# A change to a kernel

A Trainium2 kernel in raw Bass. Each change is traced through the code before it is run; then its result is given, and at the end why.

## The inputs

From the reference program:

~~~python
kernel_name = 'mk_gnn_resnorm_d1_gnn_r8_3e2c7a'
_drawn_inputs = setup_inputs
def setup_inputs(seed: int=0):
    np.random.seed(seed)
    _w = jnp.asarray
    def _rec_inputs():
        import jax
        import jax.numpy as jnp
        _gk = jax.random.key(seed)
        x = -0.000202 + 1 * jax.random.normal(jax.random.fold_in(_gk, 1), (12500, 128), jnp.float32)
        _s = jax.random.randint(jax.random.fold_in(_gk, 2), (200000,), 0, 12500, jnp.int32)
        _d = jax.random.randint(jax.random.fold_in(_gk, 3), (200000,), 0, 12500, jnp.int32)
        _loop = jnp.arange(12500, dtype=jnp.int32)
        src = jnp.concatenate([_s, _d, _loop])
        dst = jnp.concatenate([_d, _s, _loop])
        _o = jnp.argsort(dst, stable=True)
        src = src[_o]
        dst = dst[_o]
        return (x, src, dst)
    x, src, dst = _rec_inputs()
    def _L0_gnn_setup():
        import jax, jax.numpy as jnp
        import numpy as np
        N_NODES = 6250
        N_EDGES = 100000
        DIM = 128
        ATTN_DIM = 64
        key = jax.random.key(seed)
        ks = jax.random.split(key, 8)
        X = jax.random.normal(ks[0], (N_NODES, DIM), dtype=jnp.float32)
        edge_index = jax.random.randint(ks[1], (2, N_EDGES), 0, N_NODES, dtype=jnp.int64)
        s = 1.0 / np.sqrt(DIM)
        sa = 1.0 / np.sqrt(ATTN_DIM)
        Wq = jax.random.uniform(ks[2], (DIM, ATTN_DIM), jnp.float32, -s, s)
        Wk = jax.random.uniform(ks[3], (DIM, ATTN_DIM), jnp.float32, -s, s)
        Wphi = jax.random.uniform(ks[4], (ATTN_DIM,), jnp.float32, -sa, sa)
        Wy_w = jax.random.uniform(ks[5], (DIM, DIM), jnp.float32, -s, s)
        Wy_b = jax.random.uniform(ks[6], (DIM,), jnp.float32, -s, s)
        We = jax.random.uniform(ks[7], (ATTN_DIM, DIM), jnp.float32, -sa, sa)
        return {'X': X, 'edge_index': edge_index, 'Wq': Wq, 'Wk': Wk, 'Wphi': Wphi, 'Wy_w': Wy_w, 'Wy_b': Wy_b, 'We': We}
    _L0_gnn_all = _L0_gnn_setup()
    _L0_gnn_in = {k: v for k, v in _L0_gnn_all.items() if k in ('Wq', 'Wk', 'Wphi', 'Wy_w', 'Wy_b', 'We')}
    del _L0_gnn_all
    return {'x': x, 'src': src, 'dst': dst, 'L0_gnn_Wq': _L0_gnn_in['Wq'], 'L0_gnn_Wk': _L0_gnn_in['Wk'], 'L0_gnn_Wphi': _L0_gnn_in['Wphi'], 'L0_gnn_Wy_w': _L0_gnn_in['Wy_w'], 'L0_gnn_Wy_b': _L0_gnn_in['Wy_b'], 'L0_gnn_We': _L0_gnn_in['We']}
def setup_inputs(seed=0):
    import zlib
    import numpy as np
    out = dict(_drawn_inputs(seed))
    spreads = {}
    factors = {}
    for name, (base, spread) in spreads.items():
        noise = np.random.default_rng([zlib.crc32(name.encode()), seed]).standard_normal(out[name].shape)
        drawn = base * np.exp(spread * noise) if base else spread * noise
        out[name] = jnp.asarray(drawn.astype(out[name].dtype))
    for name, factor in factors.items():
        out[name] = (out[name] * factor).astype(out[name].dtype)
    return out
~~~

## The kernel

This version passes the check below. Parts that the changes do not touch are left out, as marked.

~~~python
import concourse.bass as bass
from concourse import mybir
from contextlib import ExitStack
PARTS = 128
UNIT = 8
PAIR = 2
UNITS_PER_PAIR = PAIR * PARTS // UNIT
UNITS_PER_ROW = PARTS // UNIT
CHUNK = 16
PAIRS_PER_CHUNK = CHUNK // PAIR
LOOSE_BOUND = 30.0
FAR = 65536.0
SKIP = float(1 << 21)
class Counter:
    def __init__(self, sem):
        self.sem, self.value = sem, 0
    def add(self, by):
        self.value += by
        return (self, self.value)
class Queue:
    def __init__(self):
        self.items, self.reached = [], {}
    def put(self, build, waits=(), done=None, by=1):
        need = []
        for counter, value in waits:
            if self.reached.get(counter, 0) < value:
                self.reached[counter] = value
                need.append((counter.sem, value))
        self.items.append((need, build, done.sem if done else None, by))
        return done.add(by) if done else None
    def run(self, engine):
        for need, build, sem, by in self.items:
            for s, value in need:
                engine.wait_ge(s, value)
            made = build(engine) if build else None
            if sem is not None:
                made.then_inc(sem, by)
        self.items = []
def gnn_program(nc, x, src, dst, Wq, Wk, Wphi, Wy_w, Wy_b, We, out):
    f32, i32, u32 = mybir.dt.float32, mybir.dt.int32, mybir.dt.uint32
    bf16, f16 = mybir.dt.bfloat16, mybir.dt.float16
    ALU, ACT, AX = mybir.AluOpType, mybir.ActivationFunctionType, mybir.AxisListType
    N, D = x.shape
    E = src.shape[0]
    A = Wq.shape[1]
    NB = -(-N // PARTS)
    LAST = N - (NB - 1) * PARTS
    NT = -(-E // PARTS)
    EW = E // PARTS
    EREST = E - EW * PARTS
    ROW = A + D
    SUMS = D + A + 1
    SLOT = ROW + A + 1
    TPG = min(NT, (PARTS * PARTS - NB * (UNIT - 1)) // PARTS)
    NG = -(-NT // TPG)
# ... lines 56 to 58 left out
    NP = -(-max_pairs // PAIRS_PER_CHUNK) * PAIRS_PER_CHUNK
    NTS = NP * PAIR
    LU = NTS * UNITS_PER_ROW
    MAPC = 16
    assert NP <= PARTS * MAPC and N + 1 < 1 << 14 and NB * (UNIT - 1) < PARTS * PARTS // 2
    HC = 30
    PB = 512 // NB
    GB = 4
    table = nc.dram_tensor("table", (N + 1, ROW), f32).ap()
    slist = nc.dram_tensor("sorted_list", (LU, UNIT), i32).ap()
    ctx = ExitStack()
    with ctx:
        def scope():
            return ExitStack()
        def sb(where, name, shape, dt):
            return where.enter_context(nc.sbuf_tensor(name, shape, dt))
        def sem(name):
            return Counter(ctx.enter_context(nc.semaphore(name)))
        bank = [ctx.enter_context(nc.psum_tensor(f"bank{i}", [PARTS, 512], f32)) for i in range(8)]
        row1 = sb(ctx, "row_1_to_128", [PARTS, PARTS], f32)
        part = sb(ctx, "partition_number", [PARTS, 1], f32)
        row1c = sb(ctx, "row_1_to_128_chunk", [PARTS, PARTS, CHUNK], bf16)
        identf = sb(ctx, "identity_f32", [PARTS, PARTS], f32)
        identb = sb(ctx, "identity_bf16", [PARTS, PARTS], bf16)
        before = sb(ctx, "before", [PARTS, PARTS], bf16)
        before_far = sb(ctx, "before_far", [PARTS, PARTS], bf16)
        ones = sb(ctx, "ones", [PARTS, PARTS], bf16)
        onesf = sb(ctx, "ones_f32", [1, PARTS], f32)
        pick = sb(ctx, "pick", [PARTS, 2 * TPG], bf16)
        wkq = sb(ctx, "wk_wq", [D, 2 * A], f32)
        wy = sb(ctx, "wy", [D, D], f32)
        web = sb(ctx, "we_bias", [A + 1, D], f32)
        phi = sb(ctx, "phi", [PARTS, A], f32)
        row0 = sb(ctx, "table_row_0", [1, ROW], f32)
        stat = sb(ctx, "stat", [PARTS, 8], f32)
        BOUND, NSHIFT, RMAX, GMAX, EPS9, TMP = (stat[:, i:i + 1] for i in range(6))
        passes = sb(ctx, "passes", [1, 1], i32)
        used = sb(ctx, "pairs_used", [1, 1], i32)
        q3 = sb(ctx, "q_parts", [PARTS, NB * 3 * A], bf16)
        bmap = sb(ctx, "pair_blocks", [PARTS, 2, MAPC], i32)
        Q = {k: Queue() for k in ("sync", "gpsimd", "vector", "scalar", "tensor")}
        SP, PO, VE, AC, PE = (Q[k] for k in ("sync", "gpsimd", "vector", "scalar", "tensor"))
        po, ve, ac, pe = sem("pool_done"), sem("vector_done"), sem("scalar_done"), sem("tensor_done")
        fence_sems = {k: sem(f"fence_{k}") for k in Q}
        def V(build, *waits):
            return VE.put(build, [(ve, ve.value), *waits] if ve.value else waits, ve)
        def fence():
            for k, q in Q.items():
                q.put(lambda e: e.drain(), (), fence_sems[k])
            for k, q in Q.items():
                q.put(None, [(c, c.value) for j, c in fence_sems.items() if j != k])
        ld = sem("weights_loaded")
        for dst_ap, src_ap in ((wkq[:, 0:A], Wk), (wkq[:, A:2 * A], Wq), (wy[:, :], Wy_w),
                               (web[0:A, :], We), (web[A:A + 1, :], Wy_b.rearrange("(a n) -> a n", a=1)),
                               (phi[:, :], Wphi.rearrange("(a n) -> a n", a=1).to_broadcast([PARTS, A]))):
            loaded = SP.put(lambda e, d=dst_ap, s=src_ap: e.dma_start(d, s), (), ld, 16)
        tabx = sem("table_x_written")
        AC.put(lambda e: e.dma_start(table[1:N + 1, A:ROW], x), (), tabx, 16)
        PO.put(lambda e: e.iota(row1[:, :], [[1, PARTS]], base=1, channel_multiplier=0,
                                allow_small_or_imprecise_dtypes=True), (), po)
        PO.put(lambda e: e.iota(part[:, :], [[0, 1]], base=1, channel_multiplier=1,
                                allow_small_or_imprecise_dtypes=True), (), po)
        iotas = PO.put(lambda e: e.iota(row1c[:, :, :], [[1, PARTS], [0, CHUNK]], base=1, channel_multiplier=0,
                                        allow_small_or_imprecise_dtypes=True), (), po)
        V(lambda e: e.tensor_scalar(identf[:, :], row1[:, :], part[:, :], None, ALU.is_equal), iotas)
        V(lambda e: e.tensor_scalar(identb[:, :], row1[:, :], part[:, :], None, ALU.is_equal))
        V(lambda e: e.tensor_scalar(before[:, :], row1[:, :], part[:, :], None, ALU.is_gt))
        V(lambda e: e.scalar_tensor_tensor(before_far[:, :], identf[:, :], FAR, before[:, :], ALU.mult, ALU.add))
        V(lambda e: e.memset(ones[:, :], 1.0))
        V(lambda e: e.memset(onesf[:, :], 1.0))
        V(lambda e: e.memset(pick[:, :], 0.0))
        V(lambda e: e.memset(pick[:, TPG - 1:TPG], 1.0))
        V(lambda e: e.tensor_reduce(BOUND, phi[:, :], AX.X, ALU.add, apply_absolute_value=True), loaded)
        V(lambda e: e.tensor_scalar(NSHIFT, BOUND, -1.0, None, ALU.mult))
        V(lambda e: e.tensor_scalar(passes[:, :], BOUND[0:1, :], LOOSE_BOUND, 1.0, ALU.is_ge, ALU.add))
        consts = (ve, ve.value)
        V(lambda e: e.memset(row0[:, :], 0.0))
        V(lambda e: e.tensor_scalar(row0[:, 0:A], phi[0:1, :], 0.0, 60.0, ALU.is_lt, ALU.mult))
        row0_made = V(lambda e: e.tensor_scalar(row0[:, 0:A], row0[:, 0:A], -30.0, None, ALU.add))
        tab0 = sem("table_row_0_written")
        SP.put(lambda e: e.dma_start(table[0:1, :], row0[:, :]), (row0_made,), tab0, 16)
        sort, early = scope(), scope()
        blk = sb(sort, "edge_block", [PARTS, NT], bf16)
        rec_hi = sb(sort, "record_high", [PARTS, NT], f16)
        rec_lo = sb(sort, "record_low", [PARTS, NT], f32)
        rowbc = sb(sort, "row_0_to_nb_chunk", [PARTS, NB, HC], bf16)
        sortd = sb(sort, "sorted_groups", [PARTS, NG, PARTS], i32)
        dest = sb(sort, "unit_destinations", [PARTS, NG * UNITS_PER_ROW], i32)
        counts = sb(sort, "tile_block_counts", [PARTS, NG, NB], bf16)
        base = sb(sort, "base_parts", [PARTS, 2, NG, NB], bf16)
        units = sb(sort, "run_units", [PARTS, NG, NB], f16)
        starts = sb(sort, "run_starts", [PARTS, NG, NB + 1], f16)
        srcs = sb(early, "src_edges", [PARTS, NT], i32)
        dsts = sb(early, "dst_edges", [PARTS, NT], i32)
        HR = 3
        hot0 = sb(early, "block_onehots_to_count", [PARTS, HR, NB, HC], bf16)
        xin = sb(early, "x_in", [PARTS, 2, GB, D], f32)
        xT = sb(early, "xT", [PARTS, 2, GB * PARTS], f32)
        kst = sb(early, "k_and_q", [PARTS, 2, GB, 2 * A], f32)
        rest = sb(early, "q_rest", [PARTS, GB, A], f32)
        ZU = max(z for z in range(1, 65) if LU // PARTS % z == 0)
        zeros = sb(early, "zero_units", [PARTS, ZU * UNIT], i32)
        some = lambda *w: [z for z in w if z is not None]
        def spread(col, n, m):
            return col.rearrange("p (a m) -> p a m", a=1).to_broadcast([PARTS, n, m])
        zeroed = PO.put(lambda e: e.memset(zeros[:, :], 0), (), po)
        lz = sem("list_zeroed")
        AC.put(lambda e: e.dma_start(slist.rearrange("(p r a) u -> p r (a u)", p=PARTS, a=ZU), spread(zeros[:, :], LU // PARTS // ZU, ZU * UNIT)),
               (zeroed,), lz, 16)
        el = sem("edges_loaded")
        MANY = 1 << 20
        pads = None
        if EREST:
            VE.put(lambda e: e.memset(srcs[:, EW:NT], MANY), (), ve)
            pads = VE.put(lambda e: e.memset(dsts[:, EW:NT], 0), (), ve)
        for t_, a_ in ((srcs, src), (dsts, dst)):
            SP.put(lambda e, t_=t_, a_=a_: e.dma_start(t_[:, 0:EW], a_[0:EW * PARTS].rearrange("(p c) -> p c", p=PARTS)), (), el, 16)
            if EREST:
                SP.put(lambda e, t_=t_, a_=a_: e.dma_start(t_[0:EREST, EW:NT], a_[EW * PARTS:E].rearrange("(p c) -> p c", c=1)), (pads,), el, 16)
        rows = PO.put(lambda e: e.iota(rowbc[:, :, :], [[1, NB], [0, HC]], base=0, channel_multiplier=0,
                                       allow_small_or_imprecise_dtypes=True), (), po)
        S_ = srcs[:, :]
        D_ = dsts[:, :]
        tmp = sortd[:, :, :].rearrange("p g e -> p (g e)")[:, 0:NT]
        V(lambda e: e.tensor_scalar(tmp, S_, 7, None, ALU.logical_shift_right), (el, el.value))
        V(lambda e: e.tensor_copy(blk[:, :], tmp))
        V(lambda e: e.tensor_scalar(S_, S_, PARTS - 1, None, ALU.bitwise_and))
        V(lambda e: e.scalar_tensor_tensor(D_, D_, 256.0, S_, ALU.mult, ALU.add))
        V(lambda e: e.tensor_scalar(D_, D_, 257.0, None, ALU.add))
        V(lambda e: e.tensor_scalar(tmp, D_, 11, None, ALU.logical_shift_right))
        V(lambda e: e.tensor_copy(rec_hi[:, :], tmp))
        V(lambda e: e.tensor_scalar(D_, D_, 2047, None, ALU.bitwise_and))
        V(lambda e: e.tensor_copy(rec_lo[:, :], D_))
        V(lambda e: e.memset(starts[:, :, 0:1], 0.0))
        edges_split = ve.value
        COUNT = [bank[4], bank[5]]
        count_free = [None] * 2
        hot0_n, hot0_free = [0], [None] * HR
        def count(g):
            C, T = COUNT[g % 2], g_tiles[g]
            for c0 in range(0, T, HC):
                k, m = hot0_n[0] % HR, min(HC, T - c0)
                hot0_n[0] += 1
                made = VE.put(lambda e, k=k, m=m, a=g * TPG + c0: e.tensor_tensor(
                    hot0[:, k, :, 0:m], spread(blk[:, a:a + m], NB, m), rowbc[:, :, 0:m], ALU.is_equal),
                    some(hot0_free[k], rows, (ve, edges_split)), ve)
                for t in range(c0, c0 + m):
                    hot0_free[k] = PE.put(lambda e, t=t, k=k, c0=c0: e.matmul(
                        C[0:TPG, 0:NB], pick[:, TPG - 1 - t:2 * TPG - 1 - t], hot0[:, k, :, t - c0],
                        start=t == 0, stop=t == T - 1), some(made, count_free[g % 2]), pe)
            count_free[g % 2] = AC.put(lambda e: e.activation(counts[0:TPG, g, :], C[0:TPG, 0:NB], ACT.Copy), (hot0_free[k],), ac)
        xl = [sem(f"x_loaded_{i}") for i in range(2)]
        ks = [sem(f"k_stored_{i}") for i in range(2)]
        q3v = q3[:, :].rearrange("p (b s f) -> p b s f", s=3, f=A)
        NQ = -(-NB // GB)
        n_ = {}
        def q_split(i):
            b0 = i * GB
            n = min(GB, NB - b0)
            return i % 2, b0, n, n if b0 + n < NB or LAST == PARTS else n - 1
        def node_load(i):
            s, b0, n, whole = q_split(i)
            waits = some(n_.get(("turn", i - 2)))
            if whole < n:
                waits = [VE.put(lambda e: e.memset(xin[:, s, whole, :], 0.0), waits, ve)]
            if whole:
                n_["load", i] = SP.put(lambda e: e.dma_start(
                    xin[:, s, 0:whole, :], x[b0 * PARTS:(b0 + whole) * PARTS, :].rearrange("(b p) d -> p b d", p=PARTS)),
                    waits, xl[s], 16)
            if whole < n:
                n_["load", i] = SP.put(lambda e: e.dma_start(xin[0:LAST, s, whole, :], x[(NB - 1) * PARTS:N, :]), waits, xl[s], 16)
        def node_turn(i):
            s, b0, n, whole = q_split(i)
            X = bank[s]
            for j in range(n):
                n_["turn", i] = PE.put(lambda e, j=j: e.transpose(X[:, j * PARTS:(j + 1) * PARTS], xin[:, s, j, :], identf[:, :]),
                                       some(n_["load", i], n_.get(("xT", i - 2)), consts), pe)
            n_["xT", i] = AC.put(lambda e: e.activation(xT[:, s, 0:n * PARTS], X[:, 0:n * PARTS], ACT.Copy),
                                 some(n_["turn", i], n_.get(("kq", i - 2))), ac)
        def node_product(i):
            s, b0, n, whole = q_split(i)
            B_ = bank[2 + s]
            for j in range(n):
                n_["kq", i] = PE.put(lambda e, j=j: e.matmul(B_[:, j * 2 * A:(j + 1) * 2 * A], xT[:, s, j * PARTS:(j + 1) * PARTS],
                                                             wkq[:, :], start=True, stop=True),
                                     some(n_["xT", i], n_.get(("kq_out", i - 2)), loaded), pe)
            kq = B_[:, 0:n * 2 * A].rearrange("p (b c) -> p b c", c=2 * A)
            n_["kq_out", i] = AC.put(lambda e: e.activation(kst[:, s, 0:n, :], kq, ACT.Copy),
                                     some(n_["kq", i], n_.get(("k_stored", i - 2)), n_.get(("q", i - 2))), ac)
            for w0, w, r in [(0, whole, PARTS)] * (whole > 0) + [(whole, 1, LAST)] * (whole < n):
                r0 = 1 + (b0 + w0) * PARTS
                n_["k_stored", i] = AC.put(lambda e, w0=w0, w=w, r=r, r0=r0: e.dma_start(
                    table[r0:r0 + (w - 1) * PARTS + r, 0:A].rearrange("(b p) f -> p b f", p=r),
                    kst[0:r, s, w0:w0 + w, 0:A]), (n_["kq_out", i],), ks[s], 16)
        def node_q(i):
            s, b0, n, whole = q_split(i)
            qs = kst[:, s, 0:n, A:2 * A]
            V(lambda e: e.tensor_copy(q3v[:, b0:b0 + n, 0, :], qs), n_["kq_out", i])
            V(lambda e: e.tensor_tensor(rest[:, 0:n, :], qs, q3v[:, b0:b0 + n, 0, :], ALU.subtract))
            V(lambda e: e.tensor_copy(q3v[:, b0:b0 + n, 1, :], rest[:, 0:n, :]))
            V(lambda e: e.tensor_tensor(rest[:, 0:n, :], rest[:, 0:n, :], q3v[:, b0:b0 + n, 1, :], ALU.subtract))
            n_["q", i] = V(lambda e: e.tensor_copy(q3v[:, b0:b0 + n, 2, :], rest[:, 0:n, :]))
        N_STAGES = [(node_load, 0), (node_turn, 1), (node_product, 2), (node_q, 3)]
        for i in range(max(NG, NQ + 3)):
            for stage, lag in N_STAGES:
                if 0 <= i - lag < NQ:
                    stage(i - lag)
            if i < NG:
                count(i)
        NE = NB + 1
        UPG = PARTS * UNITS_PER_ROW
        plan = scope()
        basei = sb(plan, "base_int", [PARTS, 3, PB, NB], i32)
        toti = basei[:, 0, :, :]
        unit_row = sb(plan, "unit_number_row", [PARTS, UPG], f16)
        unit_no = sb(plan, "unit_number", [PARTS, UNITS_PER_ROW], f32)
        ge = sb(plan, "unit_at_or_past_start", [PARTS, 2, UPG], f16)
        map_ge = sb(plan, "pair_past_block", [PARTS, MAPC, NB], bf16)
        stepi = sb(plan, "steps_int", [PARTS, 3, NG], i32)
        steph = sb(plan, "step_parts", [PARTS, NG, 2], f16)
        destf = sb(plan, "unit_destinations_f32", [PARTS, NG * UNITS_PER_ROW], f32)
        pair_no = sb(plan, "pair_number", [PARTS, MAPC], f32)
        bmf = sb(plan, "pair_block", [PARTS, MAPC], f32)
# ... lines 282 to 284 left out
        colp = sb(plan, "col_block_pairs", [PARTS, 4], f32)
        colpi = sb(plan, "col_block_pairs_int", [PARTS, 1], i32)
        colph = sb(plan, "col_block_pairs_f16", [PARTS, 1], f16)
        PO.put(lambda e: e.iota(unit_row[:, :], [[1, UPG]], base=0, channel_multiplier=0,
                                allow_small_or_imprecise_dtypes=True), (), po)
        PO.put(lambda e: e.iota(unit_no[:, :], [[1, UNITS_PER_ROW]], base=0, channel_multiplier=UNITS_PER_ROW,
                                allow_small_or_imprecise_dtypes=True), (), po)
        nos = PO.put(lambda e: e.iota(pair_no[:, :], [[1, MAPC]], base=0, channel_multiplier=MAPC,
                                      allow_small_or_imprecise_dtypes=True), (), po)
        assert UNIT == 8 and UNITS_PER_PAIR == 32
        TOT, BASE = bank[6], bank[7]
        tot_free = base_free = None
        counted = (ac, ac.value)
        for g0 in range(0, NG, PB):
            m = min(PB, NG - g0)
            flat_c = counts[0:TPG, g0:g0 + m, :].rearrange("p g b -> p (g b)")
            v3 = lambda ap, m=m: ap[:, 0:m * NB].rearrange("p (g b) -> p g b", b=NB)
            a = PE.put(lambda e, f=flat_c, m=m: e.matmul(TOT[:, 0:m * NB], ones[0:TPG, :], f, start=True, stop=True), some(counted, tot_free), pe)
# ... lines 303 to 315 left out
        COLS = bank[4]
# ... lines 317 to 341 left out
        GH = -(-NG // 2)
        DEST = [bank[0], bank[1]]
# ... lines 344 to 354 left out
        for h in range(-(-NG // GH)):
# ... lines 356 to 359 left out
            V(lambda e, dv=dv, df=df, m=m: e.scalar_tensor_tensor(df, dv[:, :, :, 1], 2048.0, spread(unit_no[:, :], m, UNITS_PER_ROW), ALU.mult, ALU.add),
              *some(*ge_free))
            V(lambda e, dv=dv, df=df, di=di: e.tensor_tensor(di, df, dv[:, :, :, 0], ALU.add))
        tot, pairs, pend = (rowp[:, i, :] for i in range(3))
        toti2 = toti[:, 0, :]
        V(lambda e: e.tensor_reduce(tot, units[:, :, :].rearrange("p g b -> p b g"), AX.X, ALU.add))
        V(lambda e: e.tensor_scalar(toti2, tot, float(UNITS_PER_PAIR - 1), None, ALU.add))
        V(lambda e: e.tensor_scalar(toti2, toti2, 5, None, ALU.logical_shift_right))
        V(lambda e: e.tensor_copy(pairs, toti2))
        V(lambda e: e.tensor_tensor_scan(pend, pairs, pairs, 0.0, ALU.add, ALU.bypass))
        V(lambda e: e.tensor_copy(used[:, :], pend[0:1, NB - 1:NB]))
        V(lambda e: e.tensor_tensor(map_ge[:, :, :], pair_no[:, :].rearrange("p (j a) -> p j a", a=1).to_broadcast([PARTS, MAPC, NB]),
                                    spread(pend, MAPC, NB), ALU.is_ge), nos)
        V(lambda e: e.tensor_reduce(bmf[:, :], map_ge[:, :, :], AX.X, ALU.add))
        V(lambda e: e.tensor_scalar(bmf[:, :], bmf[:, :], float(NB - 1), None, ALU.min))
        V(lambda e: e.tensor_scalar(bmap[:, 0, :], bmf[:, :], float(3 * A), None, ALU.mult))
        V(lambda e: e.tensor_scalar(bmap[:, 1, :], bmf[:, :], float(SUMS), None, ALU.mult))
        SP.put(None, [(c, c.value) for c in (*xl, *ks)])
        AC.put(None, [(lz, 16)])
        fence()
        plan.close()
        early.close()
        late = scope()
        NHC = -(-TPG // CHUNK)
        hot = sb(late, "block_onehots", [PARTS, 2, NHC, NB, CHUNK], bf16)
        hotr = sb(late, "row_onehots", [PARTS, 2, PARTS, CHUNK], bf16)
        hotc = sb(late, "col_onehots", [PARTS, 2, PARTS, CHUNK], bf16)
        recc = sb(late, "col_records", [PARTS, 2, 2, PARTS, CHUNK], f16)
        pos = sb(late, "places", [PARTS, 2, TPG], f32)
        posi = sb(late, "places_int", [PARTS, TPG], i32)
        prc = sb(late, "place_row_col_int", [PARTS, 2, TPG], i32)
        prow = sb(late, "place_row", [PARTS, 2, TPG], bf16)
        pcol = sb(late, "place_col", [PARTS, 2, TPG], bf16)
        shi = sb(late, "record_high_out", [PARTS, PARTS], f32)
        hot_made, hot_free = {}, {}
        def make_hot(g, c):
            m = min(CHUNK, g_tiles[g] - c * CHUNK)
            a = g * TPG + c * CHUNK
            hot_made[g, c] = VE.put(lambda e: e.tensor_tensor(
                hot[:, g % 2, c, :, 0:m], spread(blk[:, a:a + m], NB, m), rowbc[:, :, 0:m], ALU.is_equal),
                some(hot_free.get((g - 2, c))), ve)
        PL = [bank[0], bank[1], bank[2]]
        pl_free = [None] * 3
        pl_n = [0]
        split_done, prow_free = {}, {}
        def place(g, c):
            T = min(g_tiles[g], (c + 1) * CHUNK)
            for t0 in range(c * CHUNK, T, PB):
                m = min(PB, T - t0)
                k = pl_n[0] % 3
                pl_n[0] += 1
                P = PL[k]
                for t in range(t0, t0 + m):
                    o = P[:, (t - t0) * NB:(t - t0 + 1) * NB]
                    sel = identb[0:TPG, t:t + 1].to_broadcast([TPG, PARTS])
                    PE.put(lambda e, o=o, sel=sel: e.matmul(o, sel, base[0:TPG, 0, g, :], start=True, stop=False),
                           some(pl_free[k]), pe)
                    PE.put(lambda e, o=o, sel=sel: e.matmul(o, sel, base[0:TPG, 1, g, :], start=False, stop=False), (), pe)
                    placed = PE.put(lambda e, o=o, t=t: e.matmul(o, before_far[:, :], hot[:, g % 2, c, :, t - c * CHUNK], start=False, stop=True),
                                    (hot_made[g, c],), pe)
                pl_free[k] = VE.put(lambda e, P=P, t0=t0, m=m: e.tensor_reduce(
                    pos[:, g % 2, t0:t0 + m], P[:, 0:m * NB].rearrange("p (t b) -> p t b", b=NB), AX.X, ALU.max),
                    some(placed, split_done.get(g - 2)), ve)
            hot_free[g, c] = placed
        def split_places(g):
            T = g_tiles[g]
            V(lambda e: e.tensor_scalar(posi[:, 0:T], pos[:, g % 2, 0:T], -FAR, None, ALU.add))
            V(lambda e: e.tensor_scalar(prc[:, 0, 0:T], posi[:, 0:T], 7, None, ALU.arith_shift_right))
            V(lambda e: e.tensor_scalar(prc[:, 1, 0:T], posi[:, 0:T], PARTS - 1, None, ALU.bitwise_and))
            V(lambda e: e.tensor_scalar(prow[:, g % 2, 0:T], prc[:, 0, 0:T], 1.0, None, ALU.add))
            split_done[g] = V(lambda e: e.tensor_scalar(pcol[:, g % 2, 0:T], prc[:, 1, 0:T], 1.0, None, ALU.add))
        OUTP = [bank[5], bank[6]]
        outp_free = [None] * 2
        n_chunk = [0]
        rec_free, rec_made, gather_hi = [None] * 2, {}, {}
        move = sem("units_moved")
        def make_records(g, c):
            m = min(CHUNK, g_tiles[g] - c * CHUNK)
            a = g * TPG + c * CHUNK
            cols = slice(c * CHUNK, c * CHUNK + m)
            k = n_chunk[0] % 2
            n_chunk[0] += 1
            b = VE.put(lambda e: e.tensor_tensor(hotc[:, k, :, 0:m], spread(pcol[:, g % 2, cols], PARTS, m), row1c[:, :, 0:m], ALU.is_equal),
                       some(rec_free[k], split_done[g]), ve)
            VE.put(lambda e: e.tensor_tensor(hotr[:, k, :, 0:m], spread(prow[:, g % 2, cols], PARTS, m), row1c[:, :, 0:m], ALU.is_equal), (), ve)
            hi = VE.put(lambda e: e.tensor_tensor(recc[:, k, 0, :, 0:m], hotc[:, k, :, 0:m], spread(rec_hi[:, a:a + m], PARTS, m), ALU.mult), (b,), ve)
            for t in range(m):
                rec_made[g, c] = AC.put(lambda e, t=t: e.activation(recc[:, k, 1, :, t], hotc[:, k, :, t], ACT.Copy, scale=rec_lo[:, a + t:a + t + 1]),
                             some(b, rec_free[k]), ac)
            rec_made[g, c] = (rec_made[g, c], hi, k)
        def add_records(g, c):
            T = g_tiles[g]
            O = OUTP[g % 2]
            lo_, hi, k = rec_made[g, c]
            for t in range(min(CHUNK, T - c * CHUNK)):
                last = PE.put(lambda e, t=t: e.matmul(O[:, 0:2 * PARTS], hotr[:, k, :, t], recc[:, k, :, :, t],
                                                      start=c + t == 0, stop=c * CHUNK + t == T - 1), some(hi, lo_, outp_free[g % 2]), pe)
            rec_free[k] = last
            if c == -(-T // CHUNK) - 1:
                gather_hi[g] = AC.put(lambda e: e.activation(shi[:, :], O[:, 0:PARTS], ACT.Copy, scale=2048.0),
                                      some(last, outp_free[(g - 1) % 2]), ac)
        def merge_and_move(g):
            O = OUTP[g % 2]
            done = outp_free[g % 2] = VE.put(lambda e: e.tensor_tensor(sortd[:, g, :], shi[:, :], O[:, PARTS:2 * PARTS], ALU.add), (gather_hi[g],), ve)
            for j in range(UNITS_PER_ROW):
                o = g * UNITS_PER_ROW + j
                PO.put(lambda e, j=j, o=o: e.indirect_dma_start(
                    slist, bass.IndirectOffsetOnAxis(ap=dest[:, o:o + 1].bitcast(u32), axis=0),
                    sortd[:, g, j * UNIT:(j + 1) * UNIT], None, bounds_check=LU - 1, oob_is_err=False), (done,), move, 16)
        owed = []
        def pay():
            for g_, c_ in owed:
                add_records(g_, c_)
                if (c_ + 1) * CHUNK >= g_tiles[g_]:
                    whole_groups.append(g_)
            owed.clear()
# ... lines 476 to 506 left out
        RING = 6
# ... lines 508 to 513 left out
        rows_sb = sums[:, 0:-(-NTS // PARTS) * PARTS]
        vi = score[:, :].bitcast(i32)
        NR = -(-NTS // PARTS)
        rw, rrest = NTS // PARTS, NTS % PARTS
        ll = sem("list_loaded")
        flat = slist.rearrange("(t a) u -> t (a u)", a=UNITS_PER_ROW)
        if rrest:
            z = VE.put(lambda e: e.memset(rows_sb[:, rw * PARTS:NR * PARTS], 0.0), (), ve)
            SP.put(lambda e: e.dma_start(rows_sb[0:rrest, rw * PARTS:NR * PARTS].bitcast(i32), flat[rw * PARTS:NTS, :]), (z,), ll, 16)
        if rw:
            SP.put(lambda e: e.dma_start(rows_sb[:, 0:rw * PARTS].rearrange("p (k e) -> p k e", e=PARTS).bitcast(i32),
                                         flat[0:rw * PARTS, :].rearrange("(k p) e -> p k e", p=PARTS)), (), ll, 16)
        V(lambda e: e.tensor_copy(rows_sb, rows_sb.bitcast(i32)), (ll, ll.value))
        LB = [bank[6], bank[7]]
        lb_free = [None] * 2
        for i in range(0, NR, 4):
            k = i // 4 % 2
            n = min(4, NR - i)
            for j in range(n):
                t = PE.put(lambda e, i=i, j=j, k=k: e.transpose(LB[k][:, j * PARTS:(j + 1) * PARTS],
                           rows_sb[:, (i + j) * PARTS:(i + j + 1) * PARTS], identf[:, :]), some(lb_free[k], (ve, ve.value)), pe)
            w = min(n * PARTS, NTS - i * PARTS)
            lb_free[k] = V(lambda e, i=i, k=k, w=w: e.tensor_copy(vi[:, i * PARTS:i * PARTS + w], LB[k][:, 0:w]), t)
        V(lambda e: e.tensor_scalar(gidx[:, :], vi, 8, None, ALU.logical_shift_right))
        V(lambda e: e.tensor_scalar(vi, vi, 255, None, ALU.bitwise_and))
        V(lambda e: e.tensor_copy(lof[:, :], vi))
        V(lambda e: e.tensor_copy(lo[:, :], vi))
        V(lambda e: e.memset(slot[:, :, :, SLOT - 1:SLOT], 1.0))
        SP.put(None, [(tab0, 16)])
        AC.put(None, [(tabx, 16)])
        fence()
        before_pass = {k: q.items for k, q in Q.items()}
        for q in Q.values():
            q.items, q.reached = [], {}
        mv, mp, ma, mg = sem("m_vector"), sem("m_tensor"), sem("m_scalar"), [sem(f"m_gathered_{i}") for i in range(RING)]
        mgp = sem("m_pool")
        QK, OT, SM = [bank[0], bank[1]], [bank[2], bank[3]], [bank[4], bank[5]]
        regs = {}
        H3 = NB * SUMS // 3
        z1 = VE.put(lambda e: e.memset(sums[:, 0:H3], 0.0), (), mv)
        z2 = PO.put(lambda e: e.memset(sums[:, H3:2 * H3], 0.0), (), mgp)
        z3 = VE.put(lambda e: e.memset(sums[:, 2 * H3:NB * SUMS], 0.0), (), mv)
        tok = {}
        def load_blocks(queue, name, which, c):
            p_, c_ = c * PAIRS_PER_CHUNK // MAPC, c * PAIRS_PER_CHUNK % MAPC
            def build(e):
                if name not in regs:
                    regs[name] = [e.alloc_register(f"{name}{i}") for i in range(PAIRS_PER_CHUNK)]
                return e.load(regs[name], bmap[p_:p_ + 1, which, c_:c_ + PAIRS_PER_CHUNK])
            queue.put(build)
        def gather(p):
            r = p % RING
            for j in range(PAIR):
                t = p * PAIR + j
                tok["gather", p] = PO.put(lambda e, t=t, j=j: e.indirect_dma_start(
                    slot[:, r, j, 0:ROW], None, table, bass.IndirectOffsetOnAxis(ap=gidx[:, t:t + 1].bitcast(u32), axis=0)),
                    some(tok.get(("sum", p - RING))), mg[r], 16)
        def onehots(c):
            k = c % 2
            tok["oh", c] = VE.put(lambda e: e.tensor_tensor(oh[:, k, :, :], spread(lo[:, c * CHUNK:(c + 1) * CHUNK], PARTS, CHUNK),
                                                            row1c[:, :, :], ALU.is_equal),
                                  some(tok.get(("turn", (c - 1) * PAIRS_PER_CHUNK - 1))), mv)
        def turn(p):
            c, k = p // PAIRS_PER_CHUNK, p // PAIRS_PER_CHUNK % 2
            O = OT[p % 2][:, 0:PARTS].bitcast(bf16)
            for j in range(PAIR):
                t = p * PAIR + j
                tok["turn", p] = PE.put(lambda e, t=t, j=j: e.transpose(O[:, j * PARTS:(j + 1) * PARTS], oh[:, k, :, t % CHUNK], identb[:, :]),
                                        some(tok["oh", c], tok.get(("ohT", p - 2))), mp)
            tok["ohT", p] = AC.put(lambda e: e.activation(ohT[:, p % 3, :], O, ACT.Copy), some(tok["turn", p], tok.get(("qk", p - 3))), ma)
# ... lines 584 to 591 left out
                    def build(e, j=j, s_=s_):
                        b = e.snap(regs["pe_block"][p % PAIRS_PER_CHUNK], min_val=0, max_val=(NB - 1) * 3 * A)
                        return e.matmul(K[:, j * A:(j + 1) * A], ohT[:, p % 3, j * PARTS:(j + 1) * PARTS],
                                        q3[:, bass.ds(b + s_ * A, A)], start=False, stop=s_ == 2 and j == PAIR - 1)
# ... lines 596 to 598 left out
        def scores(p):
            r, k = p % RING, p % 2
            a = VE.put(lambda e: e.tensor_tensor(ephi[:, k], slot[:, r, :, ROW:ROW + A], spread(phi[:, :], PAIR, A), ALU.mult),
                       some(tok["e", p], tok.get(("score", p - 2))), mv)
            tok["ephi", p] = a
        def scores2(p):
            k = p % 2
            tok["score", p] = VE.put(lambda e: e.tensor_reduce(score[:, p * PAIR:(p + 1) * PAIR], ephi[:, k], AX.X, ALU.add),
                                     (tok["ephi", p],), mv)
            tok["exp", p] = AC.put(lambda e: e.activation(wexp[:, p % 4, :], score[:, p * PAIR:(p + 1) * PAIR], ACT.Exp, bias=NSHIFT),
                                   some(tok["score", p], tok.get(("ohw", p - 4))), ma)
        def weigh(p):
            for j in range(PAIR):
                t = p * PAIR + j
                tok["ohw", p] = VE.put(lambda e, t=t, j=j: e.tensor_scalar(ohw[:, p % 3, j, :], row1[:, :], lof[:, t:t + 1], wexp[:, p % 4, j:j + 1],
                                                                          ALU.is_equal, ALU.mult),
                                       some(tok["exp", p], tok.get(("sum", p - 3))), mv)
        def total(p):
            M, r = SM[p % 2], p % RING
            for j in range(PAIR):
                tok["sum", p] = PE.put(lambda e, j=j: e.matmul(M[:, 0:SUMS], ohw[:, p % 3, j, :], slot[:, r, j, A:SLOT], start=j == 0, stop=j == PAIR - 1),
                                       some(tok["ohw", p], tok.get(("acc", p - 2))), mp)
        def accumulate(p):
            if p % PAIRS_PER_CHUNK == 0:
                load_blocks(VE, "ve_block", 1, p // PAIRS_PER_CHUNK)
            def build(e):
                b = e.snap(regs["ve_block"][p % PAIRS_PER_CHUNK], min_val=0, max_val=(NB - 1) * SUMS)
                return e.tensor_tensor(sums[:, bass.ds(b, SUMS)], sums[:, bass.ds(b, SUMS)], SM[p % 2][:, 0:SUMS], ALU.add)
            tok["acc", p] = VE.put(build, some(tok["sum", p], tok.get(("acc", p - 1)), z1, z2, z3), mv)
        sure_pairs = -(-E // (PAIR * PARTS))
        NC = NP // PAIRS_PER_CHUNK
        FIRST_ASKED = min(NC, -(-sure_pairs // PAIRS_PER_CHUNK) + 1)
        parts_of_pass = {k: [] for k in Q}
        landed_at = []
        def cut():
            for k, q in Q.items():
                parts_of_pass[k].append(q.items)
                q.items = []
            landed_at.append([(c, c.value) for c in mg])
        z4 = VE.put(lambda e: e.memset(score[:, (FIRST_ASKED - 1) * CHUNK:NTS], -1e30), (), mv) if FIRST_ASKED < NC else None
        STAGES = [(gather, 0), (turn, 1), (qk, 2), (scores, 3), (total, 5), (scores2, 3), (accumulate, 6), (weigh, 4)]
# ... lines 640 to 668 left out
        FB = 2
        FX, FR = 4, 3
# ... lines 671 to 684 left out
        TT, NUM = [bank[0], bank[1]], [bank[2], bank[3]]
        TE = A + 1
        f_ = {}
        def split(i):
            b0 = i * FB
            n = min(FB, NB - b0)
            return b0, n, n if b0 + n < NB or LAST == PARTS else n - 1
        def f_load(i):
            b0, n, whole = split(i)
            k = i % FX
            w_ = some(f_.get(("res", i - FX)))
            if whole < n:
                w_ = [VE.put(lambda e: e.memset(fx[:, k, whole, :], 0.0), w_, ve)]
            if whole:
                f_["x", i] = SP.put(lambda e: e.dma_start(
                    fx[:, k, 0:whole, :], x[b0 * PARTS:(b0 + whole) * PARTS, :].rearrange("(b p) d -> p b d", p=PARTS)), w_, fl[k], 16)
            if whole < n:
                f_["x", i] = SP.put(lambda e: e.dma_start(fx[0:LAST, k, whole, :], x[(NB - 1) * PARTS:N, :]), w_, fl[k], 16)
        def f_turn(i):
            b0, n, _ = split(i)
            s = i % 2
            for j in range(n):
                PE.put(lambda e, j=j: e.transpose(TT[s][:, j * 256:j * 256 + PARTS], sv[:, b0 + j, 0:D], identf[:, :]), some(f_.get(("tT", i - 2))), pe)
                t = PE.put(lambda e, j=j: e.transpose(TT[s][0:TE, j * 256 + PARTS:(j + 1) * 256], sv[:, b0 + j, D:SUMS], identf[:, :]), (), pe)
            ttv = TT[s][:, 0:n * 256].rearrange("p (j a c) -> p j a c", a=2, c=PARTS)
            AC.put(lambda e: e.activation(tT[:, s, 0:n, 0, :], ttv[:, :, 0, :], ACT.Copy), some(t, f_.get(("num", i - 2))), ac)
            f_["tT", i] = AC.put(lambda e: e.activation(tT[0:TE, s, 0:n, 1, :], ttv[0:TE, :, 1, :], ACT.Copy), (), ac)
        def f_product(i):
            b0, n, _ = split(i)
            s = i % 2
            for j in range(n):
                o = NUM[s][:, j * D:(j + 1) * D]
                PE.put(lambda e, j=j, o=o: e.matmul(o, tT[:, s, j, 0, :], wy[:, :], start=True, stop=False), some(f_["tT", i], f_.get(("res", i - 2))), pe)
                f_["num", i] = PE.put(lambda e, j=j, o=o: e.matmul(o, tT[0:TE, s, j, 1, :], web[:, :], start=False, stop=True), (), pe)
        def f_residual(i):
            b0, n, _ = split(i)
            s, r, k = i % 2, i % FR, i % FX
            for j in range(n):
                f_["res", i] = VE.put(lambda e, j=j: e.scalar_tensor_tensor(
                    hres[:, r, j, :], NUM[s][:, j * D:(j + 1) * D], rden[:, b0 + j:b0 + j + 1], fx[:, k, j, :], ALU.mult, ALU.add),
                    some(f_["num", i], f_["x", i], eps, f_.get(("out", i - FR))), ve)
        def f_stats(i):
            b0, n, _ = split(i)
            r = i % FR
            for j in range(n):
                a = VE.put(lambda e, j=j: e.bn_stats(bst[:, r, j, :], hres[:, r, j, :]), some(f_["res", i], f_.get(("sd", i - FR))), ve)
            f_["bn", i] = a
        def f_aggregate(i):
            b0, n, _ = split(i)
            r = i % FR
            for j in range(n):
                a = VE.put(lambda e, j=j: e.bn_aggr(mvar[:, r, j, :], bst[:, r, j, :]), (f_["bn", i],), ve)
            f_["sd", i] = AC.put(lambda e: e.activation(sd[:, r, 0, 0:n], mvar[:, r, 0:n, 1], ACT.Sqrt, bias=TMP), (a,), ac)
        def f_invert(i):
            b0, n, _ = split(i)
            r = i % FR
            f_["inv", i] = VE.put(lambda e: e.reciprocal(sd[:, r, 1, 0:n], sd[:, r, 0, 0:n]), (f_["sd", i],), ve)
# ... lines 742 to 753 left out
        NF = -(-NB // FB)
        F_STAGES = [(f_load, 0), (f_turn, 2), (f_product, 3), (f_invert, 5), (f_stats, 4), (f_residual, 3), (f_norm, 5), (f_aggregate, 4)]
# ... lines 756 to 759 left out
        SP.put(None, [(c, c.value) for c in fs])
        after_pass = {k: q.items for k, q in Q.items()}
        def play(name, engine):
# ... lines 763 to 770 left out
            with engine.Fori(0, engine.snap(reg, min_val=1, max_val=2)):
                first, *asked, flush, end = parts_of_pass[name]
                def run(items):
                    q.items = items
                    q.run(engine)
                def landed(at):
                    if name == "gpsimd":
                        for c, value in landed_at[at]:
                            if value:
                                engine.wait_ge(c.sem, value)
                def steps(i):
                    if i == len(asked):
                        run(flush)
                        landed(i + 1)
                        return
                    with engine.If(pairs_used > (FIRST_ASKED + i - 1) * PAIRS_PER_CHUNK):
                        run(asked[i])
                        steps(i + 1)
                    if name == "gpsimd":
                        with engine.Else():
                            landed(i)
# ... lines 792 to 811 left out
        def _(e):
            play("sync", e)
        @block.gpsimd
        def _(e):
            play("gpsimd", e)
        @block.vector
        def _(e):
            play("vector", e)
        @block.scalar
        def _(e):
            play("scalar", e)
        @block.tensor
        def _(e):
            play("tensor", e)
        fin.close()
        main.close()
_INS = ["x", "src", "dst", "L0_gnn_Wq", "L0_gnn_Wk", "L0_gnn_Wphi", "L0_gnn_Wy_w", "L0_gnn_Wy_b", "L0_gnn_We"]
def kernel(**inputs):
# ... lines 830 to 834 left out
    for name in _INS:
        a = np.ascontiguousarray(inputs[name])
        arrays[f"in_{name}"] = a
        args.append(nc.dram_tensor(f"in_{name}", a.shape, mybir.dt.from_np(a.dtype), kind="ExternalInput").ap())
    shape = arrays["in_x"].shape
    args.append(nc.dram_tensor("out", shape, mybir.dt.float32, kind="ExternalOutput").ap())
# ... lines 841 to 844 left out
~~~

## The check

Each version is built for the chip and then run in the instruction-level simulator with its race detector on. The run must end, and the outputs must be finite and agree with the reference within bounds. A version can fail by a data race, a semaphore race, a deadlock, NaN or inf, wrong values, a read of memory that it has not written, or a refusal by the build. The simulator fills memory that was never written with NaN and refuses most reads of bytes that still belong to an earlier tile.

## Change 1, to the kernel above

~~~diff
--- before.py
+++ after.py
@@ -107,13 +107,44 @@
                 q.put(lambda e: e.drain(), (), fence_sems[k])
             for k, q in Q.items():
                 q.put(None, [(c, c.value) for j, c in fence_sems.items() if j != k])
+        sort, early = scope(), scope()
+        blk = sb(sort, "edge_block", [PARTS, NT], bf16)
+        rec_hi = sb(sort, "record_high", [PARTS, NT], f16)
+        rec_lo = sb(sort, "record_low", [PARTS, NT], f32)
+        rowbc = sb(sort, "row_0_to_nb_chunk", [PARTS, NB, HC], bf16)
+        sortd = sb(sort, "sorted_groups", [PARTS, NG, PARTS], i32)
+        dest = sb(sort, "unit_destinations", [PARTS, NG * UNITS_PER_ROW], i32)
+        counts = sb(sort, "tile_block_counts", [PARTS, NG, NB], bf16)
+        base = sb(sort, "base_parts", [PARTS, 2, NG, NB], bf16)
+        units = sb(sort, "run_units", [PARTS, NG, NB], f16)
+        starts = sb(sort, "run_starts", [PARTS, NG, NB + 1], f16)
+        srcs = sb(early, "src_edges", [PARTS, NT], i32)
+        dsts = sb(early, "dst_edges", [PARTS, NT], i32)
+        HR = 3
+        hot0 = sb(early, "block_onehots_to_count", [PARTS, HR, NB, HC], bf16)
+        xin = sb(early, "x_in", [PARTS, 2, GB, D], f32)
+        xT = sb(early, "xT", [PARTS, 2, GB * PARTS], f32)
+        kst = sb(early, "k_and_q", [PARTS, 2, GB, 2 * A], f32)
+        rest = sb(early, "q_rest", [PARTS, GB, A], f32)
+        ZU = max(z for z in range(1, 65) if LU // PARTS % z == 0)
+        zeros = sb(early, "zero_units", [PARTS, ZU * UNIT], i32)
+        some = lambda *w: [z for z in w if z is not None]
+        el = sem("edges_loaded")
+        MANY = 1 << 20
+        pads = None
+        if EREST:
+            VE.put(lambda e: e.memset(srcs[:, EW:NT], MANY), (), ve)
+            pads = VE.put(lambda e: e.memset(dsts[:, EW:NT], 0), (), ve)
+        for t_, a_ in ((srcs, src), (dsts, dst)):
+            SP.put(lambda e, t_=t_, a_=a_: e.dma_start(t_[:, 0:EW], a_[0:EW * PARTS].rearrange("(p c) -> p c", p=PARTS)), (), el, 16)
+            if EREST:
+                SP.put(lambda e, t_=t_, a_=a_: e.dma_start(t_[0:EREST, EW:NT], a_[EW * PARTS:E].rearrange("(p c) -> p c", c=1)), (pads,), el, 16)
         ld = sem("weights_loaded")
         for dst_ap, src_ap in ((wkq[:, 0:A], Wk), (wkq[:, A:2 * A], Wq), (wy[:, :], Wy_w),
                                (web[0:A, :], We), (web[A:A + 1, :], Wy_b.rearrange("(a n) -> a n", a=1)),
                                (phi[:, :], Wphi.rearrange("(a n) -> a n", a=1).to_broadcast([PARTS, A]))):
             loaded = SP.put(lambda e, d=dst_ap, s=src_ap: e.dma_start(d, s), (), ld, 16)
         tabx = sem("table_x_written")
-        AC.put(lambda e: e.dma_start(table[1:N + 1, A:ROW], x), (), tabx, 16)
         PO.put(lambda e: e.iota(row1[:, :], [[1, PARTS]], base=1, channel_multiplier=0,
                                 allow_small_or_imprecise_dtypes=True), (), po)
         PO.put(lambda e: e.iota(part[:, :], [[0, 1]], base=1, channel_multiplier=1,
@@ -137,60 +168,34 @@
         row0_made = V(lambda e: e.tensor_scalar(row0[:, 0:A], row0[:, 0:A], -30.0, None, ALU.add))
         tab0 = sem("table_row_0_written")
         SP.put(lambda e: e.dma_start(table[0:1, :], row0[:, :]), (row0_made,), tab0, 16)
-        sort, early = scope(), scope()
-        blk = sb(sort, "edge_block", [PARTS, NT], bf16)
-        rec_hi = sb(sort, "record_high", [PARTS, NT], f16)
-        rec_lo = sb(sort, "record_low", [PARTS, NT], f32)
-        rowbc = sb(sort, "row_0_to_nb_chunk", [PARTS, NB, HC], bf16)
-        sortd = sb(sort, "sorted_groups", [PARTS, NG, PARTS], i32)
-        dest = sb(sort, "unit_destinations", [PARTS, NG * UNITS_PER_ROW], i32)
-        counts = sb(sort, "tile_block_counts", [PARTS, NG, NB], bf16)
-        base = sb(sort, "base_parts", [PARTS, 2, NG, NB], bf16)
-        units = sb(sort, "run_units", [PARTS, NG, NB], f16)
-        starts = sb(sort, "run_starts", [PARTS, NG, NB + 1], f16)
-        srcs = sb(early, "src_edges", [PARTS, NT], i32)
-        dsts = sb(early, "dst_edges", [PARTS, NT], i32)
-        HR = 3
-        hot0 = sb(early, "block_onehots_to_count", [PARTS, HR, NB, HC], bf16)
-        xin = sb(early, "x_in", [PARTS, 2, GB, D], f32)
-        xT = sb(early, "xT", [PARTS, 2, GB * PARTS], f32)
-        kst = sb(early, "k_and_q", [PARTS, 2, GB, 2 * A], f32)
-        rest = sb(early, "q_rest", [PARTS, GB, A], f32)
-        ZU = max(z for z in range(1, 65) if LU // PARTS % z == 0)
-        zeros = sb(early, "zero_units", [PARTS, ZU * UNIT], i32)
-        some = lambda *w: [z for z in w if z is not None]
         def spread(col, n, m):
             return col.rearrange("p (a m) -> p a m", a=1).to_broadcast([PARTS, n, m])
         zeroed = PO.put(lambda e: e.memset(zeros[:, :], 0), (), po)
         lz = sem("list_zeroed")
-        AC.put(lambda e: e.dma_start(slist.rearrange("(p r a) u -> p r (a u)", p=PARTS, a=ZU), spread(zeros[:, :], LU // PARTS // ZU, ZU * UNIT)),
-               (zeroed,), lz, 16)
-        el = sem("edges_loaded")
-        MANY = 1 << 20
-        pads = None
-        if EREST:
-            VE.put(lambda e: e.memset(srcs[:, EW:NT], MANY), (), ve)
-            pads = VE.put(lambda e: e.memset(dsts[:, EW:NT], 0), (), ve)
-        for t_, a_ in ((srcs, src), (dsts, dst)):
-            SP.put(lambda e, t_=t_, a_=a_: e.dma_start(t_[:, 0:EW], a_[0:EW * PARTS].rearrange("(p c) -> p c", p=PARTS)), (), el, 16)
-            if EREST:
-                SP.put(lambda e, t_=t_, a_=a_: e.dma_start(t_[0:EREST, EW:NT], a_[EW * PARTS:E].rearrange("(p c) -> p c", c=1)), (pads,), el, 16)
+        def zero_list():
+            AC.put(lambda e: e.dma_start(slist.rearrange("(p r a) u -> p r (a u)", p=PARTS, a=ZU), spread(zeros[:, :], LU // PARTS // ZU, ZU * UNIT)),
+                   (zeroed,), lz, 16)
+        TX = 4
+        def table_x(i):
+            r0, r1 = N * i // TX, N * (i + 1) // TX
+            if r1 > r0:
+                AC.put(lambda e: e.dma_start(table[1 + r0:1 + r1, A:ROW], x[r0:r1, :]), (), tabx, 16)
         rows = PO.put(lambda e: e.iota(rowbc[:, :, :], [[1, NB], [0, HC]], base=0, channel_multiplier=0,
                                        allow_small_or_imprecise_dtypes=True), (), po)
         S_ = srcs[:, :]
         D_ = dsts[:, :]
         tmp = sortd[:, :, :].rearrange("p g e -> p (g e)")[:, 0:NT]
         V(lambda e: e.tensor_scalar(tmp, S_, 7, None, ALU.logical_shift_right), (el, el.value))
-        V(lambda e: e.tensor_copy(blk[:, :], tmp))
+        blk_made = V(lambda e: e.tensor_copy(blk[:, :], tmp))
         V(lambda e: e.tensor_scalar(S_, S_, PARTS - 1, None, ALU.bitwise_and))
-        V(lambda e: e.scalar_tensor_tensor(D_, D_, 256.0, S_, ALU.mult, ALU.add))
-        V(lambda e: e.tensor_scalar(D_, D_, 257.0, None, ALU.add))
-        V(lambda e: e.tensor_scalar(tmp, D_, 11, None, ALU.logical_shift_right))
-        V(lambda e: e.tensor_copy(rec_hi[:, :], tmp))
-        V(lambda e: e.tensor_scalar(D_, D_, 2047, None, ALU.bitwise_and))
-        V(lambda e: e.tensor_copy(rec_lo[:, :], D_))
+        a = AC.put(lambda e: e.activation(D_, D_, ACT.Copy, scale=256.0, bias=257.0), some((el, el.value), pads), ac)
+        V(lambda e: e.tensor_tensor(D_, D_, S_, ALU.add), a)
+        a = V(lambda e: e.tensor_scalar(tmp, D_, 11, None, ALU.logical_shift_right))
+        AC.put(lambda e: e.activation(rec_hi[:, :], tmp, ACT.Copy), (a,), ac)
+        a = V(lambda e: e.tensor_scalar(D_, D_, 2047, None, ALU.bitwise_and))
+        AC.put(lambda e: e.activation(rec_lo[:, :], D_, ACT.Copy), (a,), ac)
         V(lambda e: e.memset(starts[:, :, 0:1], 0.0))
-        edges_split = ve.value
+        edges_split = blk_made[1]
         COUNT = [bank[4], bank[5]]
         count_free = [None] * 2
         hot0_n, hot0_free = [0], [None] * HR
@@ -265,6 +270,12 @@
                     stage(i - lag)
             if i < NG:
                 count(i)
+            if 1 <= i <= TX:
+                table_x(i - 1)
+            if i == 0:
+                zero_list()
+        for i in range(max(NG, NQ + 3), TX + 1):
+            table_x(i - 1)
         NE = NB + 1
         UPG = PARTS * UNITS_PER_ROW
         plan = scope()
@@ -391,6 +402,14 @@
         prow = sb(late, "place_row", [PARTS, 2, TPG], bf16)
         pcol = sb(late, "place_col", [PARTS, 2, TPG], bf16)
         shi = sb(late, "record_high_out", [PARTS, PARTS], f32)
+        relu = sb(late, "relu_out", [PARTS, 4, NB], bf16)
+        near = sb(late, "one_minus_far", [PARTS, 1], f32)
+        bias_of = sb(late, "place_bias", [PARTS, TPG], f32)
+        V(lambda e: e.memset(bias_of[:, :], -FAR))
+        for t0 in range(0, TPG, CHUNK):
+            V(lambda e, t0=t0: e.memset(bias_of[:, t0:min(t0 + PB, t0 + CHUNK, TPG)], -1.0))
+        near_made = V(lambda e: e.memset(near[:, :], 1.0 - FAR))
+        relu_n, relu_done, summed = [0], [None] * 4, {}
         hot_made, hot_free = {}, {}
         def make_hot(g, c):
             m = min(CHUNK, g_tiles[g] - c * CHUNK)
@@ -417,13 +436,22 @@
                     PE.put(lambda e, o=o, sel=sel: e.matmul(o, sel, base[0:TPG, 1, g, :], start=False, stop=False), (), pe)
                     placed = PE.put(lambda e, o=o, t=t: e.matmul(o, before_far[:, :], hot[:, g % 2, c, :, t - c * CHUNK], start=False, stop=True),
                                     (hot_made[g, c],), pe)
+                if t0 == c * CHUNK:
+                    for t in range(t0, t0 + m):
+                        w = relu_n[0] % len(relu_done)
+                        relu_n[0] += 1
+                        pl_free[k] = relu_done[w] = AC.put(lambda e, P=P, t=t, t0=t0, w=w: e.activation(
+                            relu[:, w, :], P[:, (t - t0) * NB:(t - t0 + 1) * NB], ACT.Relu, bias=near[:, :], accum_out=pos[:, g % 2, t:t + 1]),
+                            some(placed, split_done.get(g - 2), relu_done[w], near_made), ac)
+                    summed[g] = pl_free[k]
+                    continue
                 pl_free[k] = VE.put(lambda e, P=P, t0=t0, m=m: e.tensor_reduce(
                     pos[:, g % 2, t0:t0 + m], P[:, 0:m * NB].rearrange("p (t b) -> p t b", b=NB), AX.X, ALU.max),
                     some(placed, split_done.get(g - 2)), ve)
             hot_free[g, c] = placed
         def split_places(g):
             T = g_tiles[g]
-            V(lambda e: e.tensor_scalar(posi[:, 0:T], pos[:, g % 2, 0:T], -FAR, None, ALU.add))
+            V(lambda e: e.tensor_tensor(posi[:, 0:T], pos[:, g % 2, 0:T], bias_of[:, 0:T], ALU.add), summed[g])
             V(lambda e: e.tensor_scalar(prc[:, 0, 0:T], posi[:, 0:T], 7, None, ALU.arith_shift_right))
             V(lambda e: e.tensor_scalar(prc[:, 1, 0:T], posi[:, 0:T], PARTS - 1, None, ALU.bitwise_and))
             V(lambda e: e.tensor_scalar(prow[:, g % 2, 0:T], prc[:, 0, 0:T], 1.0, None, ALU.add))
~~~

### Trace

1. The diff, in order.
 - The `sort`/`early` allocations, `some` and the edge loads (`el`, `pads`) move ahead of the weight loads.
 - The single `tabx` DMA is removed.
 - `zero_list()` and `table_x(i)` (TX = 4) replace the early AC DMAs, on `lz` and `tabx`.
 - Edge splitting moves partly to AC: `D_`, `rec_hi`, `rec_lo`. `edges_split` becomes the token of `blk`.
 - The node loop calls `zero_list` at i = 0 and `table_x` at i = 1..4.
 - New `late` buffers: `relu`, `near`, `bias_of`.
 - `place` sends the first sub-batch of each chunk to AC with Relu and `accum_out` into `pos`.
 - `split_places` adds `bias_of` in place of `-FAR`.

2. Sizes. E = 200000 + 200000 + 12500 = 412500, so EW = 3222, EREST = 84 and NT = 3223. N = 12500 gives NB = 98, PB = 512 // 98 = 5, TPG = (16384 - 686) // 128 = 122 and NG = 27. D = 128 and A = 64.

3. Do the moved allocations change lifetime or names? The `ctx` tensors up to `bmap` are all allocated before the moved block, and only semaphores come between the old and new places. `early` still closes after `plan`. `some`, `el` and `MANY` are defined before use; `spread` is first called after its definition. No byte changes owner.

4. Moved edge loads. The two VE memsets now take `ve` to 2, and `pads` is (ve, 2). SP issues the srcs body, the srcs remainder after ve >= 2, then the two for dsts, so `el` ends at 64. The memsets touch column 3222 and the body loads columns 0..3221; the remainder load waits for `pads`. The first `V` waits ve >= 2. SP then issues six weight DMAs, and `loaded` is (ld, 96). Nothing VE does before its first `loaded` wait is needed by SP beyond ve >= 2, so no cycle forms.

5. The split on AC. `a = AC.put(... activation(D_, D_, ACT.Copy, scale=256.0, bias=257.0), some((el, el.value), pads), ac)` waits for all 64 of `el` and the pad memset. The largest result is 12499 * 256 + 257 = 3200001, below 2^24, so fp32 holds it exactly. `tensor_tensor(D_, D_, S_, ALU.add)` waits (ac, 1) and the previous VE step, which masked `S_`. The sum equals the old one; a padded edge gives 257 either way.

6. Does `rec_hi` on AC race with later VE work? It reads `tmp` after the shift; the following VE step rewrites only `D_`. `tmp` aliases `sortd`, next written in `merge_and_move`, after `fence()`. `rec_lo` waits for the mask with 2047. `make_records` reads both after the fence, whose drains cover ACT. Values reach about 1562 (f16 exact) and 2047. Closed.

7. `edges_split = blk_made[1]`: `count` reads only `blk` and `rowbc`, and the token is that of the copy into `blk`. VE has by then waited for a higher `ve`, so the elided wait loses nothing.

8. `zero_list` at i = 0 waits `zeroed` and takes `lz` to 16; `AC.put(None, [(lz, 16)])` covers it before `early` closes. One DMA, one wait value.

9. `place` on AC. First batch: g = 0, c = 0, t = 0..4. Each activation waits `placed`, the last matmul of the batch in bank P, plus `near_made` and `relu_done[w]`; w runs 0, 1, 2, 3, 0. `pl_free[k]` is the last AC token, and the next matmul user of that bank waits on it. The VE reductions of t = 5..9 use another bank. The selected block holds FAR + place, so Relu gives place + 1; other blocks hold values well below 65535 and give 0. The sum is place + 1, and `bias_of` is -1 there.

10. Does `bias_of` match the split? It sets columns t0 .. t0+4 of each 16 to -1, and `place` sends exactly those to AC. Last group: T = 3223 - 26 * 122 = 51, whose last chunk is 48..50, all on AC. The padded column t = 50 is there; pad edges match no block, the sum is 0, posi is -1, the shifted row is -1, and prow is 0, which `row1c` (from 1) never equals. `split_places` waits `summed[g]`, the final AC token, and the VE chain covers the other columns. Reuse of `pos` waits `split_done[g-2]`. Growth is about 1.3 KiB per partition.

11. `table_x`. Boundaries are 0, 3125, 6250, 9375, 12500, four DMAs, each `tabx, 16`. NG = 27, so they are issued at i = 1, 2, 3, 4 and `tabx.value` reaches 64. Columns A:ROW do not meet the k stores in 0:A. Who waits for them? The printed consumer, untouched by the diff, is `AC.put(None, [(tabx, 16)])` just before the third fence. It asks for 16 of 64.

12. Can that wait stand for all four? No printed line waits between the DMAs on `tabx`, so several of them may be in flight together. The Trainium skill's page "DMA: Bandwidth & Descriptors" states that each DMA's sixteen increments come from engines that finish independently, and that two DMAs in flight sharing one semaphore let a wait pass on a mixture of increments. So `tabx >= 16` can be met by pieces of any of the four, and proves none complete.

13. Does something else cover it? `fence()` adds `e.drain()`, which the code supplements with explicit waits for every DMA counter (`xl`, `ks`, `lz`, `tab0`); the same skill page names the completion semaphore as the ordering a DMA has. The SP wait on `ks` concerns other semaphores, and here it does not settle which `tabx` increments the wait counts. After the fence, `gather` on PO reads `table` rows 0..12500, including columns A:ROW. The last 48 increments of `tabx` thus have no wait.

14. Ranking. The arithmetic, the AC split and the Relu path close. The remaining fault lies in the stale value 16 against four increments of 16, on every schedule. It shows in the wait itself, which different increments can meet. The wait is reached before any gather, so the forecast is a semaphore race, with a data race on `table` as the nearest alternative.

Verdict before the run: it fails with a semaphore race (chance of passing: 4 in 100).

### Result

The version failed with a semaphore race.

~~~text
SemaphoreRace: Activation (I-52633) waits for semaphore $111 table_x_written >= 16, which can be met by Activation (I-46374) (incremented it to 16) and also by Activation (I-46403) (incremented it to 64): on hardware the wait may pass after either.
~~~

## Trying a fix

Steps 11 and 12 found this fault. The message's `table_x_written >= 16` is `AC.put(None, [(tabx, 16)])`, and its 16 and 64 are the counts after the first and the fourth `table_x` DMA. The wait has to ask for the full total, `tabx.value`, which is 64 there.

~~~diff
--- before.py
+++ after.py
@@ -569,5 +569,5 @@
         V(lambda e: e.memset(slot[:, :, :, SLOT - 1:SLOT], 1.0))
         SP.put(None, [(tab0, 16)])
-        AC.put(None, [(tabx, 16)])
+        AC.put(None, [(tabx, tabx.value)])
         fence()
         before_pass = {k: q.items for k, q in Q.items()}
~~~

All four `table_x` calls stand before this line, so `tabx.value` is 64 and only the complete set of increments meets the wait. The third fence then orders the gathers on Pool after all four table writes. No buffer or semaphore is added. The remaining risk is a second fault that the race hid, in the Relu sums, the space of the new `late` buffers or a left-out line; the trace closed the printed ones. Chance of passing: 88 in 100.

The patched version passed the check.

The run confirms that asking for `tabx.value` removes the race on `table_x_written` and that no second fault shows in the simulator; the patched version was not run on a chip. The patch cures the fault and keeps all of change 1, with no wait added between the four DMAs. The other literal waits for DMAs, on `lz` and `tab0`, each follow a single printed DMA and needed no mending.

## Why change 1 failed

Before the change one DMA raised `tabx` to 16, so a count of 16 meant that it was complete. After the split only the full total of all four DMAs means that, and `fence()` passes the order on to the Pool queue.

A chip is likely not harmed here (not run): SP waits for the full `ks` counts of later k stores on the same queue, and by the DMA page each engine's increment lands only after that engine's earlier writes. The deciding rule is from the Trainium skill's "DMA: Bandwidth & Descriptors" page: with two DMAs in flight on one semaphore, a partial count does not show which bytes landed, and the issuing sequencer of an HWDGE copy posts 16 - k increments at once.

The trace in hindsight. The forecast was right. Steps 11 and 12 decided it.

Step 12's "each DMA's sixteen increments come from engines that finish independently" is false for this AC (HWDGE) DMA: only k engines post. With 3125 rows as the slowest dimension on both sides, k is likely 5, so 11 would be posted at once; two such DMAs give 22, above 16, before any data need land.

Step 13's "explicit waits for every DMA counter (`xl`, `ks`, `lz`, `tab0`)" is false: `el`, `ld` and `ll` are waited for by their consumers instead, and `tabx` has its own wait there.

Step 7's "`count` reads only `blk` and `rowbc`" holds for its compare alone: its matmuls also read `pick`, which is written earlier in the same VE chain, so the conclusion stands.

The failing run reports only the race on `table_x_written` and settles nothing about the values of the AC split or the Relu path; the pass of the patched version does, in the simulator.

To carry over. When one DMA is split into several on the same semaphore, recount every wait on that semaphore, including those far from the edit: where the pieces can be in flight together, a wait for the old full count no longer shows that any one of them has landed.
